# A change to a kernel

A Trainium2 kernel in raw Bass for eight cores. Each change is traced through the code before it is run; then its result is given, and at the end why.

## The inputs

The reference program's inputs, by name, type and shape, before any split over the cores:

~~~text
x: float32 [4, 512, 512]
ctx_1024: float32 [4, 512, 256]
g_xattn: float32 [2]
g_ffn: float32 [2]
L0_xattn_Wq: float32 [128, 256]
L0_xattn_bq: float32 [128]
L0_xattn_Wk: float32 [128, 256]
L0_xattn_bk: float32 [128]
L0_ffn_w_gate_up: float32 [4096, 512]
L0_ffn_w_down: float32 [512, 2048]
L1_xattn_Wq: float32 [512, 2048]
L1_xattn_Wk: float32 [256, 2048]
L1_xattn_Wv: float32 [256, 2048]
L1_xattn_Wo: float32 [2048, 512]
L1_xattn_gq: float32 [128]
L1_xattn_gk: float32 [128]
L1_ffn_gate_w: float32 [512, 8]
L1_ffn_w1: float32 [8, 512, 256]
L1_ffn_b1: float32 [8, 256]
L1_ffn_w2: float32 [8, 256, 512]
L1_ffn_b2: float32 [8, 512]
L1_ffn_shared_w1: float32 [512, 512]
L1_ffn_shared_b1: float32 [512]
L1_ffn_shared_w2: float32 [512, 512]
L1_ffn_shared_b2: float32 [512]
~~~

## The kernel

This version passes the check below. Parts that the changes do not touch are left out, as marked.

~~~python
from contextlib import ExitStack
import numpy as np
from concourse import mybir
F32 = mybir.dt.float32
F32R = mybir.dt.float32r
ALU = mybir.AluOpType
ACT = mybir.ActivationFunctionType
AX_X = mybir.AxisListType.X
CORES = 8
P = 128
B, S, D = 4, 512, 512
N = B * S // CORES
HALVES = S // N
T = N // P
SC = S // P
DC = D // P
CC = 256 // P
INTER = 2048
GCOLS = 256
IC = GCOLS // P
SWIGLU_GROUPS = INTER // GCOLS
H, HD = 16, 128
PAIRS = H // 2
QUADS = H // 4
E = 8
EXPERT_GROUPS = E + 2
EPS = 1e-5
B2_ROWS = 64 + E + 1
TILE = 1024
# ... lines 30 to 36 stand in the diff
    ("g", 2): [("K", 1, 0), ("K", 1, 1)], ("u", 2): [("K", 1, 2), ("K", 1, 3)],
    ("u", 3): [("KT", 1, 0), ("KT", 1, 1)], ("d", 2): [("KT", 1, 2), ("KT", 1, 3)],
    ("g", 4): [("K", 2, 0), ("K", 2, 1)], ("u", 4): [("K", 2, 2), ("K", 2, 3)],
    ("u", 5): [("KT", 2, 0), ("KT", 2, 1)], ("d", 4): [("KT", 2, 2), ("KT", 2, 3)],
    ("g", 6): [("K", 3, 0), ("K", 3, 1)], ("u", 6): [("K", 3, 2), ("K", 3, 3)],
    ("d", 6): [("KT", 3, j) for j in range(4)],
}
SWIGLU_ORDER = []
for _g in range(SWIGLU_GROUPS + 1):
    for _block in ([("g", _g), ("u", _g)] if _g < SWIGLU_GROUPS else []) + ([("d", _g - 1)] if _g else []):
        SWIGLU_ORDER += [_block] + SWIGLU_FILL.get(_block, [])
# ... lines 48 to 64 left out
GAP_FILL = [("V", 2, t) for t in range(4)] + [("V", 3, t) for t in range(4)]
# ... lines 66 to 68 left out
OUT_FIRST = {h: [(h - 1, t) for t in range(T)] for h in range(1, H)}
# ... lines 70 to 72 left out
OUT_ORDER = [x for h in range(1, H - 1) for x in OUT_FIRST[h]] + OUT_EARLY + OUT_FIRST[H - 1] + OUT_LAST
# ... lines 74 to 78 left out
ATTENTION_TILES = [("Wq", 1)] + [x for p in range(2, PAIRS) for x in (("Wq", p), ("Wo", p - 2))] + [
    ("Wo", PAIRS - 2), ("Wo", PAIRS - 1)]
EXPERT_TILES = [("w1", 0)] + [x for g in range(1, EXPERT_GROUPS) for x in (("w1", g), ("w2", g - 1))] + [
    ("w2", EXPERT_GROUPS - 1)]
LAST_PARTS = [(t, slice(0, D)) for t in range(T - 1)] + [(T - 1, slice(n * D // 2, (n + 1) * D // 2)) for n in range(2)]
# ... lines 84 to 101 left out
def expert_parts(g):
    return LAST_PARTS if g == EXPERT_GROUPS - 1 else [(t, slice(0, D)) for t in range(T)]
def f32(ap):
    return ap.bitcast(F32)
def build(nc, x_in, ctx_in, wa_in, wkv_in, wb_in, wc_in, wd_in, cols_in, gate_in, b2_in, out):
    ctx = ExitStack()
    with ctx:
        def sb(name, shape, dt=F32):
            return ctx.enter_context(nc.sbuf_tensor(name, shape, dt))
        def sem(name):
            return ctx.enter_context(nc.semaphore(name))
        X = sb("X", [P, T, D])
        XN = sb("XN", [P, T, D])
        P32 = XN
        RAW = sb("RAW", [P, RAW_SLOTS, TILE])
        SQ = sb("SQ", [P, 4 * (HD + 1)])
        SQ_K = SQ[:, :].rearrange("p (h d) -> p h d", h=4)
        IDENT = sb("IDENT", [P, P])
        COLS = sb("COLS", [P, NCOL])
        GATE_RAW = sb("GATE_RAW", [P, DC, E])
        with nc.sbuf_tensor("LAST_ROWS", [P, 2, CC, P], F32R) as LAST_ROWS:
            pass
        B2_RAW = sb("B2_RAW", [B2_ROWS, D])
        TRI = sb("TRI", [P, E, E])
# ... lines 126 to 142 left out
        SQ_Q = sb("SQ_Q", [P, 2, HD + 1])
        RQ = sb("RQ", [P, 2, 2, T])
        XTh = sb("XTh", [P, DC, N], F32R)
        XTl = sb("XTl", [P, DC, N], F32R)
# ... lines 147 to 150 left out
        KT = sb("KT", [P, H * 2 * S], F32R)
# ... lines 152 to 155 left out
        PS = ctx.enter_context(nc.psum_tensor("PS", [P, 8, 512], F32))
# ... lines 157 to 164 left out
        warm = sem("warm")
        setup, cols_ld, tanh_done, gqk_done, ln_shift = (sem(n) for n in ("setup", "cols_ld", "tanh_done", "gqk_done", "ln_shift"))
        x_ld = [sem(f"x_ld{t}") for t in range(T)]
        raw_ld = [sem(f"raw_ld{k}") for k in range(RAW_SLOTS)]
        w_hi, w_lo = sem("w_hi"), [sem("w_lo_pool"), sem("w_lo_vector")]
        ctx_ld = [sem(f"ctx_ld{c}") for c in range(CC)]
        ctx_hi, ctx_lo, wa_hi, wa_lo = (sem(n) for n in ("ctx_hi", "ctx_lo", "wa_hi", "wa_lo"))
        ln_stat, ln_mv, ln_ve, ln_rstd, ln_xn, ln_tr, ln_hi, ln_lo = (
            sem("ln_" + n) for n in ("stat", "mv", "ve", "rstd", "xn", "tr", "hi", "lo"))
        kv_mm = sem("kv_mm")
        kv_free = {bank: sem(f"kv_free{bank}") for bank in (0, 1, 2, 3, 6, 7)}
        k_cp, k_pow, k_sum, k_eps, k_rms, k_norm, v_hi, kt_hi = (sem(n) for n in ("k_cp", "k_pow", "k_sum", "k_eps", "k_rms", "k_norm", "v_hi", "kt_hi"))
        a_qk_mm, a_qk_hi, a_qk_lo, a_e_mm, a_max, a_exp, a_rsum, a_nrm, a_t_mm, a_t_hi, a_t_lo, a_o_mm, a_acc = (
            sem("a_" + n) for n in ("qk_mm", "qk_hi", "qk_lo", "e_mm", "max", "exp", "rsum", "nrm", "t_mm", "t_hi", "t_lo",
                                    "o_mm", "acc"))
        g_mm, u_mm, silu, h32, h_hi, h_lo, d_mm, b_acc = (
            sem("b_" + n) for n in ("g_mm", "u_mm", "silu", "h32", "h_hi", "h_lo", "d_mm", "acc"))
        q_mm, q_cp, q_pow, q_sq, qt_mm, q_hi, q_lo, vq, rq, s_mm, c_max, c_nb, c_exp, c_rsum, c_nrm, c_t_mm, c_t_hi, c_t_lo = (
            sem("c_" + n) for n in ("q_mm", "q_cp", "q_pow", "q_sq", "qt_mm", "q_hi", "q_lo", "vq", "rq", "s_mm", "max", "nb", "exp", "rsum", "nrm",
                                    "t_mm", "t_hi", "t_lo"))
        pv_mm, o_hi, o_lo, wo_mm, c_acc = (sem("c_" + n) for n in ("pv_mm", "o_hi", "o_lo", "wo_mm", "acc"))
        last_rows = sem("last_rows")
        gate_ld, b2_zero, gate_hi, gate_lo, b2_hi, b2_lo, tri = (
# ... lines 188 to 193 stand in the diff
            kind, k = tile
            if kind in ("K", "V"):
                return wkv_in[k, "KV".index(kind)]
            if kind in ("g", "u", "d"):
                return wb_in[k, "gud".index(kind)]
            if kind in ("Wq", "Wo"):
                return wc_in[k, ("Wq", "Wo").index(kind)]
            return wd_in[k, ("w1", "w2").index(kind)]
        def tile_done(tile):
            kind, k = tile
            return {"K": (kv_mm, 0), "V": (kv_mm, 0), "g": (g_mm, k + 1), "u": (u_mm, k + 1), "d": (d_mm, T * (k + 1)),
                    "Wq": (q_mm, 2 * k + 2), "Wo": (wo_mm, max(wo_count(2 * k + j, t) for j in range(2) for t in range(T)) if kind == "Wo" else 0), "w1": (e1_mm, IC * (k + 1)),
# ... lines 206 to 209 left out
        def parts(tile):
            slot = TILE_AT[tile] % RING
            return W_hi[:, slot, :], W_lo[:, slot, :]
        def wait_tile(pe, tile):
            i = TILE_AT[tile]
            pe.wait_ge(w_lo[LO_ON_VECTOR[i]], lo_count(i))
        def tile_hi(act, i):
# ... lines 217 to 220 left out
            nc.scalar.activation(W_hi[:, i % RING, :], RAW[:, slot, :], ACT.Copy).then_inc(w_hi, 1)
# ... lines 222 to 225 left out
        def lo_after(eng, ops, tile):
            i = TILE_AT[tile] + RING
            if i < len(TILES) and LO_ON_VECTOR[i] == (ops is nc.vector):
                tile_lo(eng, ops, i)
        def tile_after(act, tile):
            i = TILE_AT[tile] + RING
            if i < len(TILES):
                tile_hi(act, i)
# ... lines 234 to 246 left out
        def ln_minus_mean(pool, k, t):
            pool.wait_ge(ln_rstd, T * k + t + 1)
            nc.gpsimd.tensor_scalar(SHIFT[:, t:t + 1], MV[:, t, 0:1], RSTD[:, t:t + 1], -1.0, ALU.mult,
                                    ALU.mult).then_inc(ln_shift, 1)
        def ln_scale_scalar(act, t, shifts):
            act.wait_ge(ln_shift, shifts)
            nc.scalar.activation(XN[:, t, :], X[:, t, :], ACT.Identity, bias=SHIFT[:, t:t + 1],
                                 scale=RSTD[:, t:t + 1]).then_inc(ln_xn, 1)
        def ln_scale(dve, k, t):
            dve.wait_ge(ln_rstd, T * k + t + 1)
            nc.vector.tensor_scalar(XN[:, t, :], X[:, t, :], MV[:, t, 0:1], RSTD[:, t:t + 1], ALU.subtract,
                                    ALU.mult).then_inc(ln_xn, 1)
        def ln_transpose(pe, k, t):
            pe.wait_ge(ln_xn, T * k + t + 1)
            for c in range(DC):
                last = nc.tensor.transpose(PS[:, LN_BANKS[k][t], c * P:(c + 1) * P], XN[:, t, c * P:(c + 1) * P], IDENT[:, :])
            last.then_inc(ln_tr, 1)
        def ln_tile(k, t):
            rows = slice(t * P, (t + 1) * P)
            return PS[:, LN_BANKS[k][t], :].rearrange("p (c n) -> p c n", c=DC), XTh[:, :, rows], XTl[:, :, rows]
        def ln_hi_part(act, k, t):
            bank, hi, _ = ln_tile(k, t)
            act.wait_ge(ln_tr, T * k + t + 1)
            nc.scalar.activation(hi, bank, ACT.Copy).then_inc(ln_hi, 1)
        def ln_lo_part(dve, k, t):
            bank, hi, lo = ln_tile(k, t)
            dve.wait_ge(ln_hi, T * k + t + 1)
            nc.vector.tensor_tensor(lo, bank, f32(hi), ALU.subtract).then_inc(ln_lo, 1)
        def kv_products(pe, task, which):
            kind, q, t = task
            wh, wl = parts((kind, q))
            rows = slice(t * P, (t + 1) * P)
            for k in which:
# ... lines 280 to 283 left out
                x, w = ((CTh, wh), (CTl, wh), (CTh, wl))[k]
                for c in range(CC):
                    stationary = LAST_ROWS[:, k % 2, c, :] if task == GAP_FILL[7] else x[:, c, rows]
                    last = nc.tensor.matmul(PS[:, KV_BANK[kv_at(task)], :], stationary, w[:, c * 512:(c + 1) * 512],
                                            start=c == 0 and k == 0, stop=c == CC - 1 and k == 2)
            return last
        def ln_scale_half(dve, n):
            part = slice(n * 2 * P, (n + 1) * 2 * P)
            dve.wait_ge(ln_rstd, T * 4)
            nc.vector.tensor_scalar(XN[:, 1, part], X[:, 1, part], MV[:, 1, 0:1], RSTD[:, 1:2], ALU.subtract,
                                    ALU.mult).then_inc(ln_xn, 1)
        def ln_transpose_half(pe, n):
            pe.wait_ge(ln_xn, T * 3 + 2 + n)
            for c in (2 * n, 2 * n + 1):
                last = nc.tensor.transpose(PS[:, HALF_BANKS[n], c * P:(c + 1) * P], XN[:, 1, c * P:(c + 1) * P], IDENT[:, :])
            last.then_inc(ln_tr, 1)
        def ln_half(n):
            cs, rows = slice(2 * n, 2 * n + 2), slice(P, 2 * P)
            bank = PS[:, HALF_BANKS[n], :].rearrange("p (c n) -> p c n", c=DC)
            return bank[:, cs], XTh[:, cs, rows], XTl[:, cs, rows]
        def ln_hi_half(act, n):
            bank, hi, _ = ln_half(n)
            act.wait_ge(ln_tr, T * 3 + 2 + n)
            nc.scalar.activation(hi, bank, ACT.Copy).then_inc(ln_hi, 1)
        def ln_lo_half(dve, n):
            bank, hi, lo = ln_half(n)
            dve.wait_ge(ln_hi, T * 3 + 2 + n)
            nc.vector.tensor_tensor(lo, bank, f32(hi), ALU.subtract).then_inc(ln_lo, 1)
        def kv_tensor(pe, task):
# ... lines 313 to 319 left out
            if task in (("V", 1, 2), ("V", 1, 3)):
                pe.wait_ge(ln_lo, t - 1)
            if kv_done(n) > 1:
                pe.wait_ge(kv_free[bank], kv_done(n) - 1)
            if kind == "KT":
                for c in range(SC):
                    pe.wait_ge(k_norm, SC * q + c + 1)
                    last = nc.tensor.transpose(PS[:, bank, c * P:(c + 1) * P], K32[:, c, t * HD:(t + 1) * HD], IDENT[:, :])
# ... lines 328 to 331 left out
        def kv_scalar(act, task):
# ... lines 333 to 336 left out
            if kind == "K":
                nc.scalar.activation(K32[:, t, :], bank, ACT.Copy).then_inc(kv_free[KV_BANK[n]], 1)
            elif kind == "KT":
                nc.scalar.activation(keys(4 * q + t)[0], bank, ACT.Copy, scale=GQK[:, 0:1]).then_inc(kt_hi, 1)
            else:
                nc.scalar.activation(values(q)[0][:, t, :], bank, ACT.Copy).then_inc(v_hi, 1)
# ... lines 343 to 348 left out
        def kv_vector(dve, task):
# ... lines 350 to 359 left out
            elif kind == "KT":
                kh, kl = keys(4 * q + t)
                dve.wait_ge(kt_hi, kv_count("KT", task))
                nc.vector.scalar_tensor_tensor(kl, bank, GQK[:, 0:1], f32(kh), ALU.mult, ALU.subtract).then_inc(
# ... lines 364 to 368 left out
        def k_scale(pool, q, t):
# ... lines 370 to 374 left out
            nc.gpsimd.tensor_tensor(k, k, RK[:, t, :].unsqueeze(2).to_broadcast([P, 4, HD]), ALU.mult).then_inc(k_norm, 1)
# ... lines 376 to 383 left out
        Hh, Hl = (QH[:, k, :].rearrange("p (i n) -> p i n", i=IC) for k in range(2))
        Qh, Ql = (QH[:, k, :].rearrange("p (h n) -> p h n", h=2) for k in range(2))
        def head_parts(h):
            at = 2 * S * h
            return KT[:, at:at + N], KT[:, at + N:at + 2 * N]
        EH = [[KT[:, 2048 * s + 512 * k:2048 * s + 512 * (k + 1)].rearrange("p (i n) -> p i n", i=IC) for k in range(2)]
              for s in range(2)]
        GW = KT[:, 4096:4096 + DC * 2 * E].rearrange("p (c e) -> p c e", c=DC)
        GWh, GWl = GW[:, :, 0:E], GW[:, :, E:2 * E]
        B2, GT = KT[0:B2_ROWS, 5120:5632], KT[0:B2_ROWS, 6144:6144 + N]
        B2_LO, GT_LO = slice(32, 32 + E + 1), slice(64, 64 + E + 1)
        def expert_bank(g, n):
            return E2_BANK[g % 2] + n if n < T else E2_BANK[1 - g % 2]
        BIAS = [COLS[:, COL_BQ:COL_BQ + 1], COLS[:, COL_BK:COL_BK + 1]]
        QK_PARTS = [(0, slice(0, S), 2), (1, slice(0, S // 2), 3), (1, slice(S // 2, S), 0)]
        GATE_BANK, UP_BANK = [6, 4], [7, 5]
        Q_BANK, O_BANK, S_BANK, T_BANK = 2, 3, 4, 6
# ... lines 401 to 406 stand in the diff
        RANK = SQ[:, 16:32].rearrange("p (t e) -> p t e", t=T)
        GATES = SQ[:, 192:384].rearrange("p (t k e) -> p t k e", t=T, k=3)
        GS = SQ[:, 50:66].rearrange("p (t e) -> p t e", t=T)
        LGT = SQ[0:2 * E, 128:128 + N]
        LMAX, GSUM = SQ[:, 66:68], SQ[:, 68:70]
        CMP, CEQ = (SQ[:, 192 + 128 * k:320 + 128 * k].rearrange("p (t e j) -> p t e j", t=T, e=E) for k in range(2))
        def load_context(eng, c):
            eng.dma_start(RAW[:, 0, c * S:(c + 1) * S], ctx_in[:, c * S:(c + 1) * S]).then_inc(ctx_ld[c], 16)
        with nc.Block() as block:
            @block.sync
            def _(sp):
                sp.dma_start(RAW[:, 1, 0:512], wa_in).then_inc(raw_ld[1], 16)
                load_context(sp, 1)
                sp.dma_start(COLS[:, :], cols_in).then_inc(cols_ld, 16)
                for c in range(CC):
                    sp.wait_ge(ctx_ld[c], 16)
                for i, tile in enumerate(TILES):
# ... lines 424 to 434 left out
                    if tile == ("Wo", 2):
                        sp.wait_ge(b2_zero, 1)
                        for k in range(3):
                            sp.dma_start(B2_RAW[32 * k:32 * k + E + 1, :], b2_in).then_inc(gate_ld, 16)
# ... lines 439 to 443 left out
            def _(pool):
                nc.gpsimd.memset(IDENT[:, :], 0.0).then_inc(setup, 1)
                pool.wait_ge(setup, 1)
                nc.gpsimd.affine_select(out=IDENT[:, :], in_=IDENT[:, :], compare_op=ALU.not_equal, fill=1.0,
# ... lines 448 to 452 left out
                nc.gpsimd.memset(SQ_Q[:, :, HD:HD + 1], HD * EPS).then_inc(vq, 1)
                nc.gpsimd.memset(TRI[:, :, :], 1.0).then_inc(tri, 1)
                pool.wait_ge(tri, 1)
                nc.gpsimd.affine_select(out=TRI[:, :, :], in_=TRI[:, :, :], compare_op=ALU.is_gt, fill=0.0, base=0,
                                        pattern=[[1, E], [-1, E]], channel_multiplier=0).then_inc(tri, 1)
                def tile_after(tile):
                    lo_after(pool, nc.gpsimd, tile)
# ... lines 460 to 467 left out
                ln_minus_mean(pool, 0, 0)
                ln_rsqrt(pool, 0, 1)
                ln_minus_mean(pool, 0, 1)
# ... lines 471 to 474 left out
                pool.wait_ge(ln_xn, T * 2)
                tile_after(("V", 0))
                k_scale(pool, 0, 0)
                k_scale(pool, 0, 1)
                tile_after(("V", 1))
                for kind, *which in EVAC_ORDER:
                    if kind == "K":
                        k_scale(pool, *which)
                    elif kind == "split":
                        if which[0] == ("d", SWIGLU_GROUPS - 2):
# ... lines 485 to 487 left out
                                ln_rsqrt(pool, 2, t)
                            pool.wait_ge(ln_xn, T * 3)
                        tile_after(which[0])
                tile_after(("V", 2))
                query_rms(0)
                tile_after(("Wq", 0))
                pool.wait_ge(kv_mm, kv_at(GAP_FILL[7]) + 1)
                nc.gpsimd.memset(B2_RAW[:, :], 0.0).then_inc(b2_zero, 1)
                query_rms(1)
                tile_after(("V", 3))
# ... lines 498 to 507 stand in the diff
                for tile in EXPERT_TILES:
                    tile_after(tile)
            @block.scalar
            def _(act):
                load_context(act, 0)
                for c in range(CC):
                    act.wait_ge(ctx_ld[c], 16)
                    nc.scalar.activation(CTh[:, c, :], RAW[:, 0, c * S:(c + 1) * S], ACT.Copy).then_inc(ctx_hi, 1)
                act.wait_ge(cols_ld, 16)
                nc.scalar.activation(TG[:, :], COLS[:, 0:4], ACT.Tanh).then_inc(tanh_done, 1)
# ... lines 518 to 525 left out
                def attention_hi(c):
                    act.wait_ge(a_t_mm, c + 1)
                    nc.scalar.activation(APTh[:, c, :], PS[:, 4 + c, :], ACT.Copy).then_inc(a_t_hi, 1)
                attention_exp(0)
                attention_exp(1)
                ln_scale_scalar(act, 0, 1)
# ... lines 532 to 542 left out
                ln_scale_scalar(act, 1, 2)
# ... lines 544 to 549 left out
                tile_after(act, ("V", 0))
# ... lines 551 to 559 left out
                tile_after(act, ("V", 1))
                def hidden_hi(g):
# ... lines 562 to 564 left out
                    nc.scalar.activation(QH[:, 0, :], PS[:, UP_BANK[g % 2], :], ACT.Copy).then_inc(h_hi, 1)
                for block_ in EVAC_ORDER:
                    kind, g = block_[:2]
                    if kind == "split":
                        tile_after(act, g)
# ... lines 570 to 584 left out
                def copy_queries(p, t):
                    act.wait_ge(q_mm, T * p + t + 1)
                    if p:
                        act.wait_ge(qt_mm, p)
                    pair = slice(t * 2 * HD, (t + 1) * 2 * HD)
                    nc.scalar.activation(Q32[:, pair], PS[:, query_bank(p, t), pair], ACT.Copy).then_inc(q_cp, 1)
                def square_queries(p, t):
# ... lines 592 to 594 left out
                    pair = slice(t * 2 * HD, (t + 1) * 2 * HD)
                    nc.scalar.activation(SQ_Q[:, :, 0:HD], Q32[:, pair].rearrange("p (j d) -> p j d", j=2), ACT.Square).then_inc(q_pow, 1)
                def split_queries(p):
                    act.wait_ge(qt_mm, p + 1)
                    if p:
                        act.wait_ge(s_mm, T * 2 * p)
                    nc.scalar.activation(QH[:, 0, :], PS[:, Q_BANK, :], ACT.Copy).then_inc(q_hi, 1)
# ... lines 602 to 606 left out
                def head_hi(h):
                    act.wait_ge(pv_mm, h + 1)
                    nc.scalar.activation(head_parts(h)[0], PS[:, O_BANK, 0:N], ACT.Copy).then_inc(o_hi, 1)
# ... lines 610 to 614 left out
                tile_after(act, ("V", 2))
# ... lines 616 to 628 left out
                for h in range(H):
                    if h:
                        head_hi(h - 1)
                    for j in range(2):
# ... lines 633 to 635 left out
                        nc.scalar.activation(CP[:, 0, 512 * j:512 * (j + 1)], PS[:, T_BANK + j, :], ACT.Copy).then_inc(c_t_hi, 1)
                    for tile in FIRST_RELEASES.get(h, []):
                        tile_after(act, tile)
                    if h == 0:
                        tile_after(act, ("Wq", 0))
                    if h + 1 < H:
                        exps(h + 1, 0)
                    if 0 < h < H - QUERY_LEAD and h % 2 == 0:
                        copy_queries((h + QUERY_LEAD) // 2, 1)
                        square_queries((h + QUERY_LEAD) // 2, 1)
                    if h + 1 < H:
# ... lines 647 to 651 left out
                    if h + QUERY_LEAD < H and h % 2:
                        copy_queries((h + QUERY_LEAD) // 2, 0)
                        square_queries((h + QUERY_LEAD) // 2, 0)
                    for tile in SECOND_RELEASES.get(h, []):
                        tile_after(act, tile)
                    if h and h % 2 == 0 and h + 2 < H:
                        split_queries(h // 2 + 1)
                    if h == 0:
                        tile_after(act, ("V", 3))
                    if h == 8:
                        act.wait_ge(gate_ld, 64)
                        act.wait_ge(s_mm, T * 7)
                        nc.scalar.activation(GWh, GATE_RAW[:, :, :], ACT.Copy).then_inc(gate_hi, 1)
                head_hi(H - 1)
                act.wait_ge(warm, 2)
# ... lines 667 to 694 stand in the diff
                    if g == 2:
                        nc.scalar.activation(B2, B2_RAW[:, :], ACT.Copy).then_inc(b2_hi, 1)
                    if g == 3:
                        act.wait_ge(gt_mm, 1)
                        nc.scalar.activation(GT, PS[0:B2_ROWS, GT_BANK, 0:N], ACT.Copy).then_inc(gt_hi, 1)
                    if g:
                        tile_after(act, ("w2", g - 1))
            @block.vector
            def _(dve):
                dve.wait_ge(raw_ld[1], 16)
# ... lines 705 to 712 left out
                dve.wait_ge(cols_ld, 16)
                nc.vector.tensor_scalar(GQK[:, :], COLS[:, COL_GQ:COL_GQ + 1], COLS[:, COL_GK:COL_GK + 1], float(np.sqrt(HD)),
                                        ALU.mult, ALU.mult).then_inc(gqk_done, 1)
# ... lines 716 to 722 left out
                def attention_norm(t):
# ... lines 724 to 726 left out
                    nc.vector.tensor_scalar(AP32[:, t, :], AP32[:, t, :], RSUM[:, t:t + 1], None, ALU.mult).then_inc(a_nrm, 1)
# ... lines 728 to 747 left out
                for t in range(T):
                    ln_lo_part(dve, 0, t)
                def residual(t, done, value, gate, acc, bank=0):
                    dve.wait_ge(done, value)
                    nc.vector.scalar_tensor_tensor(X[:, t, :], PS[:, bank + t, :], TG[:, gate:gate + 1], X[:, t, :], ALU.mult,
# ... lines 753 to 762 left out
                ln_scale(dve, 1, 0)
                kv_vector(dve, ("V", 1, 2))
                ln_scale(dve, 1, 1)
                kv_vector(dve, ("V", 1, 3))
                ln_lo_part(dve, 1, 0)
                ln_lo_part(dve, 1, 1)
# ... lines 769 to 776 left out
                for block_ in EVAC_ORDER:
# ... lines 778 to 782 left out
                    elif kind == "u":
# ... lines 784 to 786 left out
                        nc.vector.tensor_tensor(up, SIL, up, ALU.mult).then_inc(h32, 1)
# ... lines 788 to 799 left out
                for t in range(T):
                    ln_scale(dve, 2, t)
# ... lines 802 to 804 left out
                for t in range(T):
                    ln_lo_part(dve, 2, t)
                for task in GAP_FILL[2:4]:
                    kv_vector(dve, task)
                def query_sums(p, t):
# ... lines 810 to 815 left out
                    nc.vector.tensor_reduce(VQ.rearrange("p (j t) -> p t j", j=2)[:, t, :], SQ_Q[:, :, :], AX_X,
                                            ALU.add).then_inc(q_sq, 1)
                def queries_lo(p):
                    dve.wait_ge(q_hi, p + 1)
                    nc.vector.tensor_tensor(QH[:, 1, :], PS[:, Q_BANK, :], f32(QH[:, 0, :]), ALU.subtract).then_inc(q_lo, 1)
                def maximum(h, t):
# ... lines 822 to 829 left out
                    nc.vector.tensor_scalar(NB[:, t:t + 1], NMAX[:, t:t + 1], RQ[:, h // 2 % 2, h % 2, t:t + 1], None,
                                            ALU.mult).then_inc(c_nb, 1)
                def normalise(h):
                    for t in range(T):
# ... lines 834 to 839 left out
                        nc.vector.tensor_scalar(P32[:, t, :], PS[:, S_BANK + t, :], RSUM[:, t:t + 1], None, ALU.mult).then_inc(c_nrm, 1)
                def probs_lo(h, j):
                    half = slice(512 * j, 512 * (j + 1))
# ... lines 843 to 845 left out
                def head_lo(h):
                    dve.wait_ge(o_hi, h + 1)
                    hi, lo = head_parts(h)
                    nc.vector.tensor_tensor(lo, PS[:, O_BANK, 0:N], f32(hi), ALU.subtract).then_inc(o_lo, 1)
# ... lines 850 to 859 left out
                for h in range(H):
# ... lines 861 to 865 left out
                    if h + 1 < H:
# ... lines 867 to 869 left out
                    if h + 1 < H:
                        normalise(h + 1)
                    if h == 0:
                        queries_lo(1)
                    if h + QUERY_LEAD < H:
                        query_sums((h + QUERY_LEAD) // 2, (h + 1) % 2)
                    if h and h % 2 == 0 and h + 2 < H:
                        queries_lo(h // 2 + 1)
                    if h == 8:
                        dve.wait_ge(gate_hi, 1)
                        nc.vector.tensor_tensor(GWl, GATE_RAW[:, :, :], f32(GWh), ALU.subtract).then_inc(gate_lo, 1)
# ... lines 881 to 894 stand in the diff
                steps = [0]
                def step(ins):
                    steps[0] += 1
                    ins.then_inc(gate_step, 1)
                    dve.wait_ge(gate_step, steps[0])
                def rank_logits():
                    dve.wait_ge(lg_mm, 1)
                    dve.wait_ge(tri, 2)
                    stacked = PS[:, LG_BANK, 0:T * 2 * E].rearrange("p (t k e) -> p t e k", t=T, k=2)
                    step(nc.vector.tensor_reduce(LOG, stacked, AX_X, ALU.add))
                    every = [P, T, E, E]
                    mine, other = LOG.unsqueeze(3).to_broadcast(every), LOG.unsqueeze(2).to_broadcast(every)
                    nc.vector.tensor_tensor(CMP, other, mine, ALU.is_gt)
                    step(nc.vector.tensor_tensor(CEQ, other, mine, ALU.is_equal))
                    step(nc.vector.tensor_tensor(CEQ, CEQ, TRI[:, :, :].unsqueeze(1).to_broadcast(every), ALU.mult))
# ... lines 910 to 913 left out
                    nc.vector.tensor_tensor(LOG, LOG, LMAX.unsqueeze(2).to_broadcast([P, T, E]), ALU.subtract).then_inc(lg, 1)
                def gate_weights():
                    dve.wait_ge(gate_exp, 1)
                    step(nc.vector.tensor_tensor(RANK, LOG, RANK, ALU.mult))
# ... lines 918 to 920 left out
                    nc.vector.memset(GATES[:, :, :, E:E + 1], 1.0)
                    thrice = [P, T, 3, E]
                    step(nc.vector.tensor_tensor(GATES[:, :, :, 0:E], RANK.unsqueeze(2).to_broadcast(thrice),
                                                 LMAX.unsqueeze(2).unsqueeze(3).to_broadcast(thrice), ALU.mult))
                    step(nc.vector.tensor_scalar(GS, GATES[:, :, 0, 0:E], TG[:, 3:4], None, ALU.mult))
# ... lines 926 to 930 left out
                def add_expert(g):
                    for n, (t, part) in enumerate(expert_parts(g)):
# ... lines 933 to 936 left out
                        nc.vector.scalar_tensor_tensor(X[:, t, part], PS[:, expert_bank(g, n), part], gate, X[:, t, part],
                                                       ALU.mult, ALU.add).then_inc(d_acc, 1)
                for g in range(EXPERT_GROUPS):
# ... lines 940 to 947 left out
                    if g == 4:
                        dve.wait_ge(gt_hi, 1)
                        nc.vector.tensor_tensor(GT[GT_LO], PS[GT_LO, GT_BANK, 0:N], f32(GT[GT_LO]), ALU.subtract).then_inc(gt_lo, 1)
                    lo_after(dve, nc.vector, ("w1", g))
# ... lines 952 to 956 left out
            def _(pe):
                def keep_warm(products, bank):
                    for _ in range(products):
                        nc.tensor.matmul(PS[:, bank, 0:P], IDENT[:, :], IDENT[:, :], start=True, stop=True)
                pe.wait_ge(setup, 4)
                keep_warm(WARM_UP, 0)
                for j, cols, bank in QK_PARTS:
                    for sem_, value, w, rows, c in ((ctx_hi, 1, WAh, CTh, 0), (wa_lo, 1, WAl, CTh, 0), (ctx_hi, 2, WAh, CTh, 1),
                                                    (wa_lo, 1, WAl, CTh, 1), (ctx_lo, 1, WAh, CTl, 0), (ctx_lo, 2, WAh, CTl, 1)):
                        pe.wait_ge(sem_, value)
                        if sem_ is ctx_hi:
                            pe.wait_ge(wa_hi, 1)
                        last = nc.tensor.matmul(PS[:, bank, cols], w[:, c, j * P:(j + 1) * P], rows[:, c, cols],
                                                start=c == 0 and sem_ is ctx_hi, stop=c == CC - 1 and sem_ is ctx_lo)
                    last.then_inc(a_qk_mm, 1)
                for q, k in ((QKh, QKh), (QKl, QKh), (QKh, QKl)):
                    if q is k:
                        pe.wait_ge(a_qk_hi, 3)
                    else:
                        pe.wait_ge(a_qk_lo, 1 if q is QKl else 3)
                    for t in range(SC):
                        last = nc.tensor.matmul(PS[:, 4 + t, :], q[:, 0, t * P:(t + 1) * P], k[:, 1, :], start=q is k, stop=k is QKl)
                        if k is QKl:
# ... lines 980 to 982 left out
                for c in range(SC):
                    for t in range(SC):
                        if c == 0:
                            pe.wait_ge(a_nrm, t + 1)
                        last = nc.tensor.transpose(PS[:, 4 + c, t * P:(t + 1) * P], AP32[:, t, c * P:(c + 1) * P], IDENT[:, :])
# ... lines 988 to 996 left out
                for t in range(T):
                    rows = slice(t * P, (t + 1) * P)
                    pe.wait_ge(ln_hi, t + 1)
                    for x, a in ((XTh, APTh), (XTh, APTl), (XTl, APTh)):
                        if x is XTl:
                            pe.wait_ge(ln_lo, t + 1)
                        for c in range(DC):
                            if t == 0 and a is APTh and x is XTh:
                                pe.wait_ge(a_t_hi, c + 1)
                            if t == 0 and c == 0 and a is APTh and x is XTh:
                                pe.wait_ge(a_t_lo, 1)
                            if t == 1 and c == 0 and a is APTh and x is XTh:
                                pe.wait_ge(a_t_lo, 2)
                            if t == 0 and a is APTl:
# ... lines 1011 to 1020 left out
                pe.wait_ge(ln_lo, T * 2)
                pe.wait_ge(a_acc, T)
                for block_ in SWIGLU_ORDER:
# ... lines 1024 to 1028 left out
                    wh, wl = parts(block_)
                    if kind == "d":
                        pe.wait_ge(h_lo, g + 1)
                        for t in range(T):
                            rows = slice(t * P, (t + 1) * P)
# ... lines 1034 to 1041 left out
                    for i in range(IC):
                        for c in range(DC):
                            w = slice(c * GCOLS + i * P, c * GCOLS + (i + 1) * P)
                            last = three(nc, PS[:, bank, i * N:(i + 1) * N], wh[:, w], wl[:, w], XTh[:, c, :], XTl[:, c, :],
                                         c == 0, c == DC - 1)
                    last.then_inc(g_mm if kind == "g" else u_mm, 1)
                def queries(p, t):
                    bank = query_bank(p, t)
                    if bank == O_BANK:
                        pe.wait_ge(kv_free[O_BANK], KV_BANK.count(O_BANK))
# ... lines 1052 to 1056 left out
                    wh, wl = parts(("Wq", p))
                    rows = slice(t * P, (t + 1) * P)
                    for c in range(DC):
                        w = slice(c * 2 * HD, (c + 1) * 2 * HD)
                        last = three(nc, PS[:, bank, t * 2 * HD:(t + 1) * 2 * HD], XTh[:, c, rows], XTl[:, c, rows], wh[:, w],
                                     wl[:, w], c == 0, c == DC - 1)
                    last.then_inc(q_mm, 1)
                def queries_t(p):
                    pe.wait_ge(q_cp, T * (p + 1))
                    for j in range(2):
                        for t in range(T):
                            last = nc.tensor.transpose(PS[:, Q_BANK, j * N + t * P:j * N + (t + 1) * P],
                                                       Q32[:, (2 * t + j) * HD:(2 * t + j + 1) * HD], IDENT[:, :])
                    last.then_inc(qt_mm, 1)
                def scores(h):
                    kh, kl = keys(h)
                    pe.wait_ge(q_lo, h // 2 + 1)
                    for t in range(T):
                        if h:
                            pe.wait_ge(c_nrm, T * (h - 1) + t + 1)
                        rows = slice(t * P, (t + 1) * P)
                        three(nc, PS[:, S_BANK + t, :], Qh[:, h % 2, rows], Ql[:, h % 2, rows], kh, kl, True, True).then_inc(s_mm, 1)
                def probs_t(h):
                    for j in range(2):
                        if h:
                            pe.wait_ge(c_t_lo, 2 * (h - 1) + j + 1)
                        for c in range(2):
                            for t in range(T):
                                if j == 0:
                                    pe.wait_ge(c_nrm, T * h + t + 1)
                                last = nc.tensor.transpose(PS[:, T_BANK + j, c * N + t * P:c * N + (t + 1) * P],
                                                           P32[:, t, (2 * j + c) * P:(2 * j + c + 1) * P], IDENT[:, :])
                        last.then_inc(c_t_mm, 1)
                def heads_out(h):
                    vh, vl = values(h // 4)
                    d = slice(h % 4 * HD, (h % 4 + 1) * HD)
# ... lines 1093 to 1096 left out
                    for c in range(SC):
                        pe.wait_ge(c_t_lo, 2 * h + c // 2 + 1)
                        last = three(nc, PS[:, O_BANK, 0:N], vh[:, c, d], vl[:, c, d], PTh[:, c, :], PTl[:, c, :], c == 0,
                                     c == SC - 1)
                    last.then_inc(pv_mm, 1)
                def out_product(h, t):
                    wait_tile(pe, ("Wo", h // 2))
                    wh, wl = parts(("Wo", h // 2))
                    w = slice(h % 2 * D, (h % 2 + 1) * D)
# ... lines 1106 to 1108 left out
                    rows = slice(t * P, (t + 1) * P)
                    hi, lo = head_parts(h)
                    nc.tensor.matmul(PS[:, t, :], hi[:, rows], wh[:, w], start=h == 0, stop=False)
                    nc.tensor.matmul(PS[:, t, :], hi[:, rows], wl[:, w], start=False, stop=False)
                    pe.wait_ge(o_lo, h + 1)
                    nc.tensor.matmul(PS[:, t, :], lo[:, rows], wh[:, w], start=False, stop=h == H - 1).then_inc(wo_mm, 1)
# ... lines 1115 to 1119 left out
                pe.wait_ge(kv_free[Q_BANK], KV_BANK.count(Q_BANK))
                for t in range(T):
                    pe.wait_ge(ln_lo, T * 2 + t + 1)
# ... lines 1123 to 1132 left out
                for h in range(H):
                    if h == H - 1:
# ... lines 1135 to 1137 left out
                    if h + 1 < H:
                        scores(h + 1)
                    if h and h + QUERY_LEAD < H:
# ... lines 1141 to 1147 left out
                    if h and h % 2 == 0 and h + 2 < H:
                        queries_t(h // 2 + 1)
                    if h:
                        heads_out(h)
                for product in OUT_LAST:
                    out_product(*product)
                def expert_in(g):
                    wait_tile(pe, ("w1", g))
                    if g >= 2:
                        pe.wait_ge(e_lo, g - 1)
                    wh, wl = parts(("w1", g))
                    for i in range(IC):
                        for c in range(DC):
                            w = slice(c * GCOLS + i * P, c * GCOLS + (i + 1) * P)
# ... lines 1162 to 1184 stand in the diff
                    pe.wait_ge(e_lo, g + 1)
                    wh, wl = parts(("w2", g))
                    hh, hl = EH[g % 2]
                    for n, (t, part) in enumerate(expert_parts(g)):
                        rows = slice(t * P, (t + 1) * P)
                        if n >= T:
                            pe.wait_ge(d_acc, T * g)
                        elif g >= 2:
                            pe.wait_ge(d_acc, T * (g - 2) + t + 1)
                        for i in range(IC):
                            w = slice(i * D + part.start, i * D + part.stop)
                            last = three(nc, PS[:, expert_bank(g, n), part], hh[:, i, rows], hl[:, i, rows], wh[:, w], wl[:, w],
                                         i == 0, i == IC - 1 and not last_g)
# ... lines 1198 to 1218 stand in the diff
                        pe.wait_ge(lgt, 1)
                        for t in range(T):
                            last = nc.tensor.transpose(PS[:, LG_BANK, t * 2 * E:(t + 1) * 2 * E], LGT[:, t * P:(t + 1) * P],
                                                       IDENT[0:2 * E, 0:2 * E])
                        last.then_inc(lg_mm, 1)
                    if g == 3:
                        pe.wait_ge(gates, 1)
                        for t in range(T):
                            last = nc.tensor.transpose(PS[0:B2_ROWS, GT_BANK, t * P:(t + 1) * P],
                                                       GATES[:, t].rearrange("p k e -> p (k e)")[:, 0:B2_ROWS], IDENT[:, :])
# ... lines 1229 to 1233 left out
def layout(inputs):
# ... lines 1235 to 1239 left out
    quads = [slice(q * 4 * HD, (q + 1) * 4 * HD) for q in range(QUADS)]
    wkv = np.stack([np.stack([chunks(a["L1_xattn_Wk"][:, s], CC), chunks(a["L1_xattn_Wv"][:, s], CC)]) for s in quads])
    gate_up, w_down = a["L0_ffn_w_gate_up"], a["L0_ffn_w_down"]
    wb = np.stack([np.stack([chunks(gate_up[g * GCOLS:(g + 1) * GCOLS].T, DC),
                             chunks(gate_up[INTER + g * GCOLS:INTER + (g + 1) * GCOLS].T, DC),
                             chunks(w_down[:, g * GCOLS:(g + 1) * GCOLS].T, IC)]) for g in range(SWIGLU_GROUPS)])
    pairs = [slice(h * 2 * HD, (h + 1) * 2 * HD) for h in range(PAIRS)]
    wc = np.stack([np.stack([chunks(a["L1_xattn_Wq"][:, s], DC), chunks(a["L1_xattn_Wo"][s], 2)]) for s in pairs])
    halves = [slice(k * GCOLS, (k + 1) * GCOLS) for k in range(2)]
    w1, w2, b1 = ([shared[0], *experts, shared[1]] for experts, shared in (
# ... lines 1250 to 1252 left out
    wd = np.stack([np.stack([chunks(u, DC), chunks(v, IC)]) for u, v in zip(w1, w2)])
    gates = [np.broadcast_to(g, (P,)) for g in (a["g_xattn"][0], a["g_ffn"][0], a["g_xattn"][1], a["g_ffn"][1])]
    cols = np.stack([*gates, a["L0_xattn_bq"], a["L0_xattn_bk"], a["L1_xattn_gq"], a["L1_xattn_gk"],
                     *(v[i * P:(i + 1) * P] for v in b1 for i in range(IC))], axis=1)
    gate_w = a["L1_ffn_gate_w"].reshape(DC, P, E).transpose(1, 0, 2)
# ... lines 1258 to 1260 left out
    return [{"x": np.ascontiguousarray(a["x"][c // HALVES, c % HALVES * N:(c % HALVES + 1) * N]),
             "ctx_t": np.ascontiguousarray(ctx_t[c // HALVES]), **same} for c in range(CORES)]
def kernel(**inputs):
# ... lines 1264 to 1268 left out
    out = nc.dram_tensor("out", (N, D), F32, kind="ExternalOutput").ap()
# ... lines 1270 to 1272 left out
~~~

## The check

Each version is built for the chip and then run in the instruction-level simulator with its race detector on. The run must end, and the outputs must be finite and agree with the reference within bounds. A version can fail by a data race, a semaphore race, a deadlock, NaN or inf, wrong values, a read of memory that it has not written, or a refusal by the build. The simulator fills memory that was never written with NaN and refuses most reads of bytes that still belong to an earlier tile.

## Change 1, to the kernel above

~~~diff
--- before.py
+++ after.py
@@ -30,7 +30,7 @@
 COL_BQ, COL_BK, COL_GQ, COL_GK, COL_B1 = 4, 5, 6, 7, 8
 NCOL = COL_B1 + EXPERT_GROUPS * IC
 RAW_SLOTS, RING = 3, 4
-WARM_UP, KEEP_WARM = 9, (7, 1)
+WARM_UP, KEEP_WARM = 9, (2, 1)
 SWIGLU_FILL = {
     ("g", 0): [("K", 0, 2), ("K", 0, 3)],
     ("u", 1): [("KT", 0, 0), ("KT", 0, 1)], ("d", 0): [("KT", 0, 2), ("KT", 0, 3)],
@@ -188,6 +188,7 @@
             sem("d_" + n) for n in ("gate_ld", "b2_zero", "gate_hi", "gate_lo", "b2_hi", "b2_lo", "tri"))
         lgt_mm, lgt, lg_mm, lg, gate_exp, gate_step, gates, gt_mm, gt_hi, gt_lo = (
             sem("d_" + n) for n in ("lgt_mm", "lgt", "lg_mm", "lg", "gate_exp", "gate_step", "gates", "gt_mm", "gt_hi", "gt_lo"))
+        e_bias, e_t_mm = sem("d_e_bias"), sem("d_e_t_mm")
         e1_mm, e32, e_hi, e_lo, e2_mm, d_acc, stored = (
             sem("d_" + n) for n in ("e1_mm", "e32", "e_hi", "e_lo", "e2_mm", "acc", "stored"))
         def tile_source(tile):
@@ -401,6 +402,8 @@
         LG_BANK, GT_BANK, E1_BANK, E2_BANK = 0, 1, [2, 3], [4, 6]
         def query_bank(p, t):
             return O_BANK if (p, t) == (1, 1) else Q_BANK
+        ROW_BIAS = SQ_Q.rearrange("p j d -> p (j d)")[:, 0:GCOLS]
+        ONES = SQ[:, 384:384 + P]
         E32 = [PS[:, bank, :] for bank in E1_BANK]
         Q32 = SQ
         LOG = SQ[:, 0:16].rearrange("p (t e) -> p t e", t=T)
@@ -498,10 +501,16 @@
                 for h in range(H):
                     if h > 1 and h % 2 and h + 1 < H:
                         query_rms((h + 1) // 2)
+                    if h == H - 3:
+                        pool.wait_ge(cols_ld, 16)
+                        for i in range(IC):
+                            nc.gpsimd.tensor_scalar(ROW_BIAS[:, i * P:(i + 1) * P], IDENT[:, :],
+                                                    COLS[:, COL_B1 + i:COL_B1 + i + 1], None, ALU.mult).then_inc(e_bias, 1)
+                        pool.wait_ge(qt_mm, PAIRS)
+                        nc.gpsimd.memset(ONES, 1.0).then_inc(e_bias, 1)
                     for tile in FIRST_RELEASES.get(h, []) + SECOND_RELEASES.get(h, []):
                         tile_after(tile)
                 ln_rsqrt(pool, 3, 0)
-                ln_minus_mean(pool, 3, 0)
                 ln_rsqrt(pool, 3, 1)
                 tile_after(("Wo", PAIRS - 2))
                 tile_after(("Wo", PAIRS - 1))
@@ -667,28 +676,35 @@
                 nc.scalar.activation(WARM[:, 0:1], ONE[:, 0:1], ACT.Gelu).then_inc(warm, 1)
                 tile_after(act, ("Wo", PAIRS - 2))
                 def expert_hi(g):
-                    act.wait_ge(e32, IC * (g + 1))
+                    if g:
+                        act.wait_ge(e32, IC * (g + 1))
+                    else:
+                        act.wait_ge(e_t_mm, 1)
                     if g >= 2:
                         act.wait_ge(e2_mm, T * (g - 1))
                     nc.scalar.activation(EH[g % 2][0].rearrange("p i n -> p (i n)"), E32[g % 2], ACT.Copy).then_inc(e_hi, 1)
-                ln_scale_scalar(act, 0, 3)
                 ln_hi_part(act, 3, 0)
                 for n in range(2):
                     ln_hi_half(act, n)
                 tile_after(act, ("Wo", PAIRS - 1))
+                for t in range(T):
+                    act.wait_ge(e1_mm, t + 1)
+                    nc.scalar.activation(XN[:, t, 0:GCOLS], PS[:, E1_BANK[0], t * GCOLS:(t + 1) * GCOLS], ACT.Gelu).then_inc(e32, 1)
+                act.wait_ge(lgt_mm, 1)
+                nc.scalar.activation(LGT, PS[0:2 * E, GT_BANK, 0:N], ACT.Copy).then_inc(lgt, 1)
                 for g in range(EXPERT_GROUPS):
-                    for i in range(IC):
+                    for i in range(IC) if g else ():
                         act.wait_ge(e1_mm, IC * g + i + 1)
                         if i == 0:
                             act.wait_ge(e1_mm, IC * g + IC)
                         b1 = COL_B1 + IC * g + i
                         nc.scalar.activation(E32[g % 2][:, i * N:(i + 1) * N], E32[g % 2][:, i * N:(i + 1) * N], ACT.Gelu,
                                              bias=COLS[:, b1:b1 + 1]).then_inc(e32, 1)
+                    if g == 0:
+                        tile_after(act, ("w1", 0))
                     expert_hi(g)
-                    if g == 0:
-                        act.wait_ge(lgt_mm, 1)
-                        nc.scalar.activation(LGT, PS[0:2 * E, GT_BANK, 0:N], ACT.Copy).then_inc(lgt, 1)
-                    tile_after(act, ("w1", g))
+                    if g:
+                        tile_after(act, ("w1", g))
                     if g == 1:
                         act.wait_ge(lg, 1)
                         nc.scalar.activation(LOG, LOG, ACT.Exp).then_inc(gate_exp, 1)
@@ -881,14 +897,15 @@
                 head_lo(H - 1)
                 for t in range(T):
                     residual(t, wo_mm, wo_count(H - 1, t), 2, c_acc)
+                    if t:
+                        ln_scale(dve, 3, 0)
                     dve.wait_ge(c_acc, t + 1)
                     ln_stats(dve, 3, t)
                     dve.wait_ge(ln_mv, T * 3 + t + 1)
                     nc.vector.tensor_scalar(VE[:, t:t + 1], MV[:, t, 1:2], EPS, None, ALU.add).then_inc(ln_ve, 1)
+                ln_lo_part(dve, 3, 0)
                 for n in range(2):
-                    dve.wait_ge(ln_xn, T * 3 + 1)
                     ln_scale_half(dve, n)
-                ln_lo_part(dve, 3, 0)
                 for n in range(2):
                     ln_lo_half(dve, n)
                 lo_after(dve, nc.vector, ("Wo", PAIRS - 2))
@@ -1162,23 +1179,41 @@
                             last = three(nc, PS[:, E1_BANK[g % 2], i * N:(i + 1) * N], wh[:, w], wl[:, w], XTh[:, c, :],
                                          XTl[:, c, :], c == 0, c == DC - 1)
                         last.then_inc(e1_mm, 1)
-                def first_expert_in():
-                    wait_tile(pe, ("w1", 0))
+                        if (g, i) == (1, 0):
+                            first_expert_transpose()
+                def first_expert_bias():
+                    pe.wait_ge(e_bias, IC + 1)
+                    nc.tensor.matmul(PS[:, E1_BANK[0], :], ONES, ROW_BIAS.unsqueeze(1).to_broadcast([P, T, GCOLS]), start=True,
+                                     stop=False)
+                def first_expert_hi(t, c):
                     wh, wl = parts(("w1", 0))
+                    stationary = XTh[:, c, t * P:(t + 1) * P]
+                    pe.wait_ge(ln_hi, T * 3 + 1 if t == 0 else T * 3 + 2 + c // 2)
+                    for w in (wh, wl):
+                        nc.tensor.matmul(PS[:, E1_BANK[0], t * GCOLS:(t + 1) * GCOLS], stationary, w[:, c * GCOLS:(c + 1) * GCOLS],
+                                         start=False, stop=False)
+                def first_expert_lo(t):
+                    wh, wl = parts(("w1", 0))
+                    for c in range(DC):
+                        pe.wait_ge(ln_lo, T * 3 + 1 if t == 0 else T * 3 + 2 + c // 2)
+                        last = nc.tensor.matmul(PS[:, E1_BANK[0], t * GCOLS:(t + 1) * GCOLS], XTl[:, c, t * P:(t + 1) * P],
+                                                wh[:, c * GCOLS:(c + 1) * GCOLS], start=False, stop=t == T - 1 and c == DC - 1)
+                    last.then_inc(e1_mm, 1)
+                def first_expert_transpose():
+                    pe.wait_ge(e32, T)
                     for i in range(IC):
-                        region = PS[:, E1_BANK[0], i * N:(i + 1) * N]
-                        for c in range(DC):
-                            w = slice(c * GCOLS + i * P, c * GCOLS + (i + 1) * P)
-                            if i == 0:
-                                pe.wait_ge(ln_hi, T * 3 + 2 + c // 2)
-                            nc.tensor.matmul(region, wh[:, w], XTh[:, c, :], start=c == 0, stop=False)
-                            nc.tensor.matmul(region, wl[:, w], XTh[:, c, :], start=False, stop=False)
-                        for c in range(DC):
-                            w = slice(c * GCOLS + i * P, c * GCOLS + (i + 1) * P)
-                            if i == 0:
-                                pe.wait_ge(ln_lo, T * 3 + 2 + c // 2)
-                            last = nc.tensor.matmul(region, wh[:, w], XTl[:, c, :], start=False, stop=c == DC - 1)
-                        last.then_inc(e1_mm, 1)
+                        for t in range(T):
+                            last = nc.tensor.transpose(PS[:, E1_BANK[0], i * N + t * P:i * N + (t + 1) * P],
+                                                       XN[:, t, i * P:(i + 1) * P], IDENT[:, :])
+                    last.then_inc(e_t_mm, 1)
+                def logits(t):
+                    rows = slice(t * P, (t + 1) * P)
+                    for c in range(DC):
+                        for x in (XTh, XTl):
+                            last = nc.tensor.matmul(PS[0:2 * E, GT_BANK, rows], GW[:, c, :], x[:, c, rows],
+                                                    start=c == 0 and x is XTh, stop=c == DC - 1 and x is XTl)
+                    if t == T - 1:
+                        last.then_inc(lgt_mm, 1)
                 def expert_out(g):
                     last_g = g == EXPERT_GROUPS - 1
                     wait_tile(pe, ("w2", g))
@@ -1198,21 +1233,23 @@
                         if last_g:
                             last = nc.tensor.matmul(PS[:, expert_bank(g, n), part], GT[:, rows], B2[:, part], start=False, stop=True)
                         last.then_inc(e2_mm, 1)
-                keep_warm(KEEP_WARM[0], Q_BANK)
+                first_expert_bias()
+                keep_warm(KEEP_WARM[0], O_BANK)
                 ln_transpose(pe, 3, 0)
-                keep_warm(KEEP_WARM[1], Q_BANK)
+                keep_warm(KEEP_WARM[1], O_BANK)
+                wait_tile(pe, ("w1", 0))
+                for c in range(DC):
+                    first_expert_hi(0, c)
                 for n in range(2):
                     ln_transpose_half(pe, n)
-                first_expert_in()
+                first_expert_lo(0)
                 pe.wait_ge(gate_lo, 1)
                 pe.wait_ge(c_acc, T)
-                for t in range(T):
-                    rows = slice(t * P, (t + 1) * P)
-                    for c in range(DC):
-                        for x in (XTh, XTl):
-                            last = nc.tensor.matmul(PS[0:2 * E, GT_BANK, rows], GW[:, c, :], x[:, c, rows],
-                                                    start=c == 0 and x is XTh, stop=c == DC - 1 and x is XTl)
-                last.then_inc(lgt_mm, 1)
+                logits(0)
+                for c in range(DC):
+                    first_expert_hi(1, c)
+                first_expert_lo(1)
+                logits(1)
                 for g in range(1, EXPERT_GROUPS):
                     expert_in(g)
                     if g == 1:
~~~

### Trace

1. Inventory of the diff, in order.
 - `KEEP_WARM` goes from (7, 1) to (2, 1).
 - New semaphores `e_bias` and `e_t_mm`.
 - `ROW_BIAS` is columns 0:256 of the flattened `SQ_Q` (258 columns). `ONES` is `SQ[:, 384:512]`.
 - GpSimd at h = 13 writes both, with three `e_bias` increments. `ln_minus_mean(pool, 3, 0)` goes.
 - ScalarE: `expert_hi(0)` waits `e_t_mm`; `ln_scale_scalar(act, 0, 3)` goes; two Gelus read bank 2 by halves into `XN`; the `LGT` copy and the release of ("w1", 0) move.
 - VectorE: `ln_scale(dve, 3, 0)` is added; `ln_lo_part(dve, 3, 0)` moves before the halves.
 - TensorE: group 0 is computed with tokens on partitions, in bank `E1_BANK[0]` = 2, then transposed back. Logits are split by t in bank 1. `keep_warm` moves to bank 3.

2. `ROW_BIAS` bytes: is `SQ_Q` still in use at h = 13? Squares are written by `square_queries`, and the last pair is 7. `query_rms((h + 1) // 2)` runs just before on the same queue with p = 7, but its body is left out. The next new line, `pool.wait_ge(qt_mm, PAIRS)`, comes after the bias writes, so it does not guard them. The reader is `query_sums`, which increments `q_sq`. Whether `query_rms` waits on that is unseen, though it needs `VQ`, which `query_sums` produces. No fault is shown here.

3. `ONES` bytes: `Q32 = SQ` uses columns 0:512. `queries_t(p)` increments `qt_mm` once per pair; even h from 2 to 12 give p = 2 to 7, and an increment total of 8 needs the earlier two pairs as well. `pool.wait_ge(qt_mm, PAIRS)` thus covers the last transposes that read Q32. Later writers: `LGT` ends at column 384, `GATES` at 384, and `CEQ` spans 320:448 and does overlap `ONES`. `CEQ` is written after `dve.wait_ge(lg_mm, 1)`, which TensorE raises long after the bias matmul, and its matmuls complete in program order. The overlap is ordered.

4. Bias arithmetic: the moving operand is IDENT times column b1, a diagonal; ONES transposed times it gives b[n] on every row. The broadcast `[P, T, GCOLS]` gives 512 fp32 columns, one bank. `pe.wait_ge(e_bias, IC + 1)` needs 3, which is the total of the three GpSimd increments. `start=True` clears the bits of the whole bank and sets all 512 columns, so the later `start=False` products add. Values are right.

5. Bank 2 before the bias matmul: earlier readers are `split_queries` and `queries_lo`. `scores(14)` waits `q_lo` 8, so pair 7 has been read. Bank 3 for `keep_warm`: `out_product` waits `o_lo` at h + 1, and `OUT_FIRST`/`OUT_LAST` cover head 15, so both readers of the head bank are finished.

6. LN order. Normal counts: `ln_scale(dve, 3, 0)` makes `ln_xn` 7; the halves make 8 and 9. `ln_transpose` waits 7, the halves wait 8 and 9. Could `ln_lo_part(dve, 3, 0)` ahead of the halves stall? It waits `ln_hi` 7, from ScalarE, from `ln_tr` 7, from the TensorE transpose needing only `ln_xn` 7. TensorE then waits for the w1 tile, freed by the earlier Wq 7 release. No cycle. The dropped `ln_minus_mean` has lost its only printed reader, the removed `ln_scale_scalar(act, 0, 3)`.

7. Now the Gelus. TensorE sequence: `first_expert_hi(0, c)` for c = 0..3, two half transposes, `first_expert_lo(0)`, whose last matmul takes `e1_mm` to 1. Then `logits(0)` in bank 1, then `first_expert_hi(1, c)`, which writes `PS[:, 2, 256:512]`, then `first_expert_lo(1)`, taking `e1_mm` to 2.
 ScalarE for t = 0: `act.wait_ge(e1_mm, t + 1)`, so 1, then it reads `PS[:, E1_BANK[0], 0:256]`, bank 2, all 128 partitions.
 Question: does anything hold the t = 1 matmuls until that Gelu has ended?

8. Between `first_expert_lo(0)` and `first_expert_hi(1, 0)` TensorE waits on `gate_lo` 1, `c_acc` 2 and then `ln_hi` 8. `gate_lo` comes from h = 8, `c_acc` from the residuals, `ln_hi` 8 from `ln_hi_half(act, 0)`, which stands before the Gelu on ScalarE. `ln_hi` 9 also precedes it. The `ln_lo` waits come from VectorE, which depends on `ln_hi`, not on `e32`. The first TensorE wait on `e32` is in `first_expert_transpose`, after all of this. So no edge runs from Gelu t = 0 to the t = 1 products.

9. Do disjoint columns save it? The Trainium skill's PSUM page says TensorE writing while ScalarE reads the same bank and quadrant is a collision even at disjoint columns, with no arbitration by the hardware. Both accesses cover all quadrants of bank 2. `logits(0)` gives eight matmuls of delay, but delay is not ordering, and `tile_after(act, ("Wo", PAIRS - 1))` ahead of the Gelu can hold ScalarE back further. The old loop closed this exact case for its groups with `if i == 0: act.wait_ge(e1_mm, IC * g + IC)`; group 0 no longer passes through it, because `for i in range(IC) if g else ()` is empty for g = 0.

10. Remaining places. Gelu t = 1 reads after `e1_mm` 2, and the transposes back wait `e32` 2, so bank 2 is clean then. `expert_hi(0)` waits `e_t_mm` 1, raised after `expert_in(1)` has written bank 3 for i = 0; no collision there. `XN[:, t, 0:256]` is overwritten only after the LN transposes, whose results feed the products that raise `e1_mm`. `tile_done(("w1", 0))` is `e1_mm` 2, reached after the last read of that tile. `LGT` waits `lgt_mm`, raised by `logits(1)` before `expert_in(1)`; no cycle.

11. Weighing: numbers, counts and buffer reuse hold where printed. The fault found is the unordered pair on bank 2: the t = 0 Gelu read against the t = 1 matmul writes. Columns differ, so values could look right if the timing happens to separate them, but nothing orders them. The forecast is a data race reported as a PSUM bank conflict.

Verdict before the run: it fails with a data race (chance of passing: 14 in 100).

### Result

The version failed with a data race.

~~~text
PsumBankConflict: PSUM bank conflict (core 0): Activation READ(PS) and the earlier PE WRITE(PS) both use PSUM bank 2, partitions 0-31, and nothing orders them: the earlier instruction is PE instruction #1611 and engine Activation is only synchronized with PE instructions through #1599.
Prior Instruction I-4478 :  PE Matmult out=[dt.float32@PS_set+1280:[[4096, 128], [1, 256]]] in=[dt.float32r@W_lo_set+256:[[4096, 128], [1, 256]], dt.float32r@XTh_set+384:[[1024, 128], [1, 128]]] start_tensor_calc=False stop_tensor_calc=False tile_size=(128, 128) tile_position=(0, 0) 
Current Instruction I-1119 : ACT Activation wait:S[d_e1_mm]>=1 out=[dt.float32@XN_set:[[1024, 128], [1, 256]]] in=[dt.float32@PS_set+1024:[[4096, 128], [1, 256]], 0, 1, 0] func=ActivationFunctionType.Gelu  update:S[d_e32]++1
~~~

## Trying a fix

Steps 7 to 9 found it: the Gelu's `PS_set+1024` is bank 2, t = 0; PE #1611 at `PS_set+1280` is `first_expert_hi(1, 1)` with `wl`, beyond the #1599 that Activation knows. The first Gelu must wait for both halves; `e1_mm` at T supplies that, without delaying TensorE's products.

~~~diff
--- before.py
+++ after.py
@@ -689,5 +689,5 @@
                 tile_after(act, ("Wo", PAIRS - 1))
                 for t in range(T):
-                    act.wait_ge(e1_mm, t + 1)
+                    act.wait_ge(e1_mm, T)
                     nc.scalar.activation(XN[:, t, 0:GCOLS], PS[:, E1_BANK[0], t * GCOLS:(t + 1) * GCOLS], ACT.Gelu).then_inc(e32, 1)
                 act.wait_ge(lgt_mm, 1)
~~~

With `e1_mm` at 2, every group 0 product precedes both Gelus, and `first_expert_transpose` already waits for `e32` at 2 before it writes bank 2 again. TensorE needs nothing later from ScalarE to reach that count, since `ln_hi` 7 to 9 stand before the Gelus, so no cycle appears. Later increments of `e1_mm` follow the counted ones. The remaining risk is a fault in left-out bodies, such as the `SQ_Q` guard or LN banks, hidden by this stop. Chance of passing: 88 in 100.

The patched version passed the check.

The run confirms that the wait for both halves clears the conflict and that no further fault stops the check; the patched version was not run on a chip. It cures the fault: both Gelus follow every group 0 product in bank 2. It gives up the overlap of the first Gelu with the t = 1 products. "The first Gelu must wait for both halves" holds only while they share a bank. The printed lines show no other place to mend.

## Why change 1 failed

The deciding rule is in the message, and the Trainium skill's PSUM page agrees: two engines that access one bank and quadrant at the same time collide even at disjoint columns, and nothing arbitrates. Before the change, `act.wait_ge(e1_mm, IC * g + IC)` at `i == 0` protected group 0 as well. A run on a chip would be harmed whenever the two accesses overlap in time (not run).

The trace in hindsight. The forecast of the trace was right, and steps 7 to 9 decided it.

Step 5 is incomplete where it says "earlier readers are `split_queries` and `queries_lo`": `copy_queries` reads `PS[:, query_bank(p, t), pair]` too, closed because `queries_t` waits on `q_cp`. Its "cover head 15" rests on the left-out `OUT_LAST`, since `OUT_FIRST` stops at head 14.

Step 3 is incomplete too. `square_queries` also reads `Q32`, columns 384:512 included for t = 1, and `queries_t` waits on `q_cp`, not on `q_pow`, so `pool.wait_ge(qt_mm, PAIRS)` does not cover that read before the memset of `ONES`. Whether `query_rms` closes it rests on its left-out body.

Step 2 rested on the same unseen body, and step 6's tile release on the left-out tile order. The patched version keeps those lines and passed, so none of these places fails in the simulator. No second fault showed.

To carry over. When a consumer on another engine is released after the first part of a PSUM bank while TensorE goes on writing the rest of that bank, look for an edge from the consumer's read to the later writes, for a wait that holds the consumer until all of them are done, or for separate banks or separate 32-partition quadrants; disjoint columns do not order or separate them.
